# A change to a kernel

A Trainium2 kernel in raw Bass. Each change is traced through the code before it is run; then its result is given, and at the end why.

## The inputs

From the reference program:

~~~python
kernel_name = 'mk_decoder_preln_d1_seqx_r4_0b8399'
~~~

The reference program's inputs, by name, type and shape:

~~~text
x: float32 [4, 512, 512]
ctx_512: float32 [4, 64, 128]
L0_attn_mu_x: float32 [512]
L0_attn_Wx1: float32 [512, 160]
L0_attn_Wx2: float32 [5, 32, 512]
L0_attn_Wr: float32 [512, 256]
L0_attn_Ww1: float32 [512, 64]
L0_attn_Ww2: float32 [64, 256]
L0_attn_bw: float32 [256]
L0_attn_Wk: float32 [512, 256]
L0_attn_Wv: float32 [512, 512]
L0_attn_Wg: float32 [512, 512]
L0_attn_bonus: float32 [32, 8]
L0_attn_gn_w: float32 [16]
L0_attn_gn_b: float32 [16]
L0_attn_Wo: float32 [512, 512]
L0_xattn_Wq: float32 [2048, 512]
L0_xattn_w_kc_q: float32 [16, 128, 384]
L0_xattn_w_kc_kv: float32 [16, 128, 128]
L0_xattn_W_qr: float32 [16, 384, 64]
L0_xattn_W_kr: float32 [16, 128, 64]
L0_xattn_Wo: float32 [512, 2048]
L0_ffn_w_gate: float32 [2048, 512]
L0_ffn_w_up: float32 [2048, 512]
L0_ffn_w_down: float32 [512, 2048]
~~~

## The kernel

This version passes the check below. Parts that the changes do not touch are left out, as marked.

~~~python
from collections import namedtuple
from contextlib import ExitStack
import numpy as np
import concourse.bass as bass
from concourse import mybir
F32 = mybir.dt.float32
BF16 = mybir.dt.bfloat16
ACT = mybir.ActivationFunctionType
ALU = mybir.AluOpType
AX = mybir.AxisListType
P = 128
B, T, D = 4, 512, 512
KC = D // P
C = T // 2
CT = C // P
# ... lines 16 to 21 left out
NF = FF // P
NB = 8
MAGIC = 12582912.0
# ... lines 25 to 27 left out
def packing():
    widths = [
# ... lines 30 to 32 left out
        ("wk", KC * NH * HK), ("wr", KC * NH * HK), ("wv", KC * D), ("wg", KC * D), ("wo", KC * D),
# ... lines 34 to 43 left out
def psum_jobs():
# ... lines 45 to 50 left out
    back = [("xT", 0), ("xT", 1), ("sc", 0, 0), ("sc", 1, 0), ("sc", 0, 1), ("sc", 1, 1), ("at", 0, 0), ("at", 0, 1),
            ("at", 1, 0), ("at", 1, 1), ("xo", 0), ("xo", 1), ("qT", 0)]
# ... lines 53 to 60 left out
def decoder_layer(nc, x, ctx_t, ctx_roll, pack, pairs, ffn, out):
    COL, PACK_W = packing()
    ctx = ExitStack()
    with ctx:
# ... lines 65 to 69 left out
        wf = sb("wf", [P, 3, NF * D], BF16)
        gv = sb("gv", [P, 2, NPAIR // 2, KC * P])
        xin = [sb(f"xin{h}", [P, CT, D]) for h in range(2)]
        xs = sb("xs", [P, 2, CT, D])
# ... lines 74 to 86 left out
        wk, wr, wv, wg, wo = cst3("wk", KC), cst3("wr", KC), cst3("wv", KC), cst3("wg", KC), cst3("wo", KC)
# ... lines 88 to 92 left out
        RK = DE + 4 * XS
# ... lines 94 to 105 left out
        rT = area(RK, 512).rearrange("p (m t) -> p m t", m=2)
# ... lines 107 to 117 left out
        XN = XQ + 1024
# ... lines 119 to 129 left out
        xn2 = area(XN, 1024).rearrange("p (i n) -> p i n", i=CT)
        assert XN + 1024 <= 18980 + 2000, XN + 1024
        wf32 = wf[:].rearrange("p m n -> p (m n)").bitcast(F32)
# ... lines 133 to 135 left out
        assert 2 * PAIR_W + 4096 <= 3 * NF * D // 2
        gst = [gv[:, u, :, :] for u in range(2)]
        krd = [area(BK + 512 * u, 512).rearrange("p (b n) -> p b n", b=B) for u in range(2)]
        mp = [area(BK + 1024 + 256 * u, 256).rearrange("p (h n) -> p h n", h=2) for u in range(2)]
        qtr = [area(BK + 1536 + 512 * u, 512) for u in range(2)]
        ysb = [area(BK + 2560 + 1024 * u, 1024).rearrange("p (h n) -> p h n", h=2) for u in range(2)]
# ... lines 142 to 147 stand in the diff
            for n, w in PAIR_PARTS:
                if n == name:
                    return ring[u][:, at:at + w]
                at += w
        class Stat:
            def __init__(self, at):
# ... lines 154 to 156 left out
        sf, sk = Stat(0), Stat(32)
# ... lines 158 to 167 left out
        bank = [ctx.enter_context(nc.psum_tensor(f"bank{i}", [P, 512], F32)) for i in range(NB)]
        full = [sem(f"bank_full{i}") for i in range(NB)]
        freed = [sem(f"bank_freed{i}") for i in range(NB)]
        PLACE, USES, FIRST = {}, {}, {}
        before = [0] * NB
        phases = dict(zip(("pair", "weight", "front", "back"), psum_jobs()))
        for phase, times, lo, n_banks in (("pair", NPAIR // 2, 4, 4), ("weight", 3, 4, 4), ("front", NCH, 0, 4), ("back", NCH, 4, 4)):
            n = [0] * NB
            for j, name in enumerate(phases[phase]):
                k = lo + j % n_banks
# ... lines 178 to 182 left out
        def use(phase, step, *name):
            k, n = PLACE[(phase, *name)]
            before = step * USES[phase][k] + (FIRST[phase][k] + n)
            return Use(bank[k], full[k], freed[k], before, not (isinstance(before, int) and before == 0))
# ... lines 187 to 189 left out
        def read_out(phase, step, *name):
            job = use(phase, step, *name)
            return job.freed, job.before + 1
        names = ["const_in", "pack_in", "pack2_in", "ctx_in", "ring0_in", "ring1_in", "g_out0", "g_out1", "v_out0", "v_out1", "raw_in",
                 "x_in0", "x_in1", "g_in0", "g_in1", "v_in0", "v_in1", "y_out0", "y_out1",
                 "zeroed", "quant", "kv1_done", "kv_done", "prep", "asum_done", "wm_done", "wq_done", "gn2_done",
# ... lines 196 to 214 left out
        def _(sp):
            consts, early = COL["wx1"][0], COL["wr"][0]
            def load_x(b, h):
                sp.dma_start(xin[h][:], x[b, C * h:C * h + C, :].rearrange("(i p) n -> p i n", p=P)
                             ).then_inc(s[f"x_in{h}"], 16)
            sp.dma_start(wp[:, 0:consts], pack[:, 0:consts]).then_inc(s["const_in"], 16)
            sp.dma_start(cin[:, 0, :], ctx_t).then_inc(s["ctx_in"], 16)
            sp.dma_start(cin[:, 1, :], ctx_roll).then_inc(s["ctx_in"], 16)
            load_x(0, 0)
            sp.dma_start(ring[0], pairs[0]).then_inc(s["ring0_in"], 16)
            sp.dma_start(wp[:, consts:early], pack[:, consts:early]).then_inc(s["pack_in"], 16)
            sp.dma_start(ring[1], pairs[1]).then_inc(s["ring1_in"], 16)
            sp.dma_start(wp[:, early:PACK_W], pack[:, early:PACK_W]).then_inc(s["pack2_in"], 16)
            for h in range(2):
                sp.sem_inc(s[f"y_out{h}"], 1)
            def ship(pair):
                q, u = pair // 2, pair % 2
                for a in range(4):
                    sp.wait_ge(*read_out("pair", q, f"v{a // 2}{a % 2}", u))
                    sp.dma_start(vd[2 * (a % 2):2 * (a % 2) + 2, 64 * (a // 2):64 * (a // 2) + 64, pair, :],
                                 vst[u][:, a, :]).then_inc(s[f"v_out{u}"], 16)
                sp.wait_ge(*read_out("pair", q, "g3", u))
# ... lines 237 to 242 stand in the diff
                                 ).then_inc(s[f"g_in{k}"], 16)
            def repeat_values(n, units):
                for u in units:
                    m, vg = u // 4, u % 4
                    if u == 0:
                        sp.wait_ge(*read_out("front", n, "r"))
                    if u == 1:
                        sp.wait_ge(*filled("front", n, "g", 1))
                    if u >= 2:
                        sp.wait_ge(s["scanned"], 8 * n + u - 1)
                    for vv in range(4):
                        row = 64 * (vg % 2) + 16 * vv
                        sp.dma_start(vrep[u % 2][:, vv, :],
                                     vT[row:row + 16, 2 * m + vg // 2, :].unsqueeze(1).to_broadcast([16, HK, C])
                                     ).then_inc(s[f"vrep_in{u % 2}"], 16)
            def load_v(n, b, k):
                sp.wait_ge(*filled("back", n, "sc", 1, k))
                sp.dma_start(gv[:, k, :, :], vd[b, :, 4 * k:4 * k + 4, :]).then_inc(s[f"v_in{k}"], 16)
            def turn(scan, back, ahead):
                n, k = number(scan), number(back)
                if ahead and scan:
                    if back:
                        sp.wait_ge(*read_out("front", k, "wo", 1))
# ... lines 266 to 270 left out
                if scan:
                    repeat_values(n, range(4, 6))
                if back:
                    load_v(k, back[0], 1)
                if scan:
                    repeat_values(n, range(6, 8))
# ... lines 277 to 284 stand in the diff
                if not scan and not back:
                    for pair in range(NPAIR):
                        ship(pair)
                if ahead:
                    repeat_values(number(ahead), range(0, 2))
                if not scan and not back:
# ... lines 291 to 297 stand in the diff
                    sp.dma_start(out[b, C * h:C * h + C, :].rearrange("(i p) n -> p i n", p=P), xs[:, h, :, :]
                                 ).then_inc(s[f"y_out{h}"], 16)
            steps(sp, turn)
            for h in range(2):
                sp.wait_ge(s[f"y_out{h}"], 16 * B + 1)
        @block.tensor
        def _(pe):
            mm = nc.tensor.matmul
            def group(dst, pairs_, **kw):
                for n, (l, r) in enumerate(pairs_):
                    last = mm(dst, l, r, start=(n == 0), stop=(n == len(pairs_) - 1), **kw)
                return last
            def fold(pair):
# ... lines 311 to 398 left out
            def project(n, path, name, weight, j, tiles, width=P):
                i = PATHS.index(path) + 1
                if j == 0:
                    pe.wait_ge(s["mixed"], n * (2 * NPATH) + 2 * i)
                job = use("front", n, *name)
                if job.again:
                    pe.wait_ge(job.freed, job.before)
                ps, done = job.bank, job.full
                for a in range(tiles):
                    m = tiles * j + a
                    last = group(ps[0:width, C * a:C * a + C],
                                 [(weight[:, c, m * P:m * P + width], mix[i % 2][:, c, :]) for c in range(KC)])
                last.then_inc(done, 1)
# ... lines 412 to 420 left out
            def f_bonus(n):
                pe.wait_ge(s["rkb_done"], 2 * n + 2)
                job = use("front", n, "rkb")
                if job.again:
                    pe.wait_ge(job.freed, job.before)
                ps, done = job.bank, job.full
                for m in range(2):
                    last = mm(ps[:, C * m:C * m + C], rep, rkb[:, m, :], start=True, stop=True)
                last.then_inc(done, 1)
# ... lines 430 to 463 left out
            def f_out(n):
                pe.wait_ge(s["og_done"], n + 1)
                for i in range(CT):
                    job = use("front", n, "wo", i)
                    if job.again:
                        pe.wait_ge(job.freed, job.before)
                    ps, done = job.bank, job.full
                    group(ps[:], [(vT[:, c, i * P:i * P + P], wo[:, c, :]) for c in range(KC)]).then_inc(done, 1)
            def k_turn(n):
                for j in range(2):
                    job = use("back", n, "xT", j)
                    pe.wait_ge(job.freed, job.before)
                    ps, done = job.bank, job.full
                    for i in range(CT):
                        if j == 0:
                            pe.wait_ge(s["xn_b"], n * (2 * CT) + i + 1)
                        for a in range(2):
                            last = nc.tensor.transpose(ps[:, C * a + i * P:C * a + i * P + P],
                                                       xn2[:, i, (2 * j + a) * P:(2 * j + a) * P + P], ident)
                    last.then_inc(done, 1)
# ... lines 484 to 505 left out
            def k_attend(n, i):
# ... lines 507 to 510 left out
                job = use("back", n, "xo", i)
# ... lines 512 to 525 left out
            def k_gate_up(n, i, parts):
                for f in parts:
                    if (i, f) == (0, 0):
                        pe.wait_ge(*read_out("back", n, "qT", 0))
                    for m, name in ((0, "gate"), (1, "up")):
                        wx = wf[:, m, :].rearrange("p (c f) -> p c f", c=KC)
# ... lines 532 to 536 left out
            def k_hadamard(n, i):
# ... lines 538 to 552 left out
                        last = mm(ps[:, a * P:a * P + P], hT[:, j % 2, a * P:a * P + P], had, start=True, stop=True)
                    last.then_inc(done, 1)
                turned(0)
                turned(1)
                product(0)
                turned(2)
                product(1)
# ... lines 560 to 566 stand in the diff
                    pe.wait_ge(job.freed, job.before)
                    ps, done = job.bank, job.full
                    for a in range(8):
# ... lines 570 to 575 stand in the diff
                job = use("back", n, "dn", i)
                pe.wait_ge(job.freed, job.before)
                ps, done = job.bank, job.full
                group(ps[:], [(qT[:, f, :], wd[:, f, :]) for f in range(NF)]).then_inc(done, 1)
# ... lines 580 to 589 stand in the diff
                    f_reduce(n, range(0, 1))
                if back:
                    k_scores(k, 0, 1)
                if scan:
                    f_reduce(n, range(1, 2))
                if back:
                    k_scores(k, 1, 1)
# ... lines 597 to 600 left out
                if quantize_now:
# ... lines 602 to 611 left out
                if scan:
                    f_out(n)
                if fold_now:
                    fold(0)
                if ahead:
                    f_turn(p)
                if fold_now:
                    fold(1)
# ... lines 620 to 630 left out
                if fold_now:
                    fold(2)
                if ahead:
                    project(p, "w", ("w1",), ww1, 0, 1, GLO)
                    mus(p, "v")
                    project(p, "k", ("k",), wk, 0, 2)
                    f_decay(p)
                if fold_now:
                    fold(3)
                    pe.wait_ge(s["pack2_in"], 16)
                if quantize_now:
                    weight_total(1)
                if back:
                    k_hadamard(k, 0)
                if ahead:
                    mus(p, "r")
                if back:
                    k_gate_up(k, 1, range(0, 4))
# ... lines 649 to 678 stand in the diff
            steps(pe, turn)
        @block.scalar
        def _(act):
            f = nc.scalar.activation
            def fold(pair):
                q, u = pair // 2, pair % 2
# ... lines 685 to 698 left out
                    job = use("pair", q, f"y{h}", u)
                    act.wait_ge(job.full, job.before + 1)
                    ps, free = job.bank, job.freed
                    f(ysb[u][:, h, :], ps[:], ACT.Copy).then_inc(free, 1)
                job = use("pair", q, "qt", u)
                act.wait_ge(job.full, job.before + 1)
# ... lines 705 to 711 stand in the diff
                    f(mags, wraw[:, 1024 * c:1024 * c + 1024], ACT.Abs, accum_out=asum[:, c:c + 1]
                      ).then_inc(s["asum_done"], 1)
            def deviation(n, t, side, per, k):
                act.wait_ge(s[f"aggr_{side}"], 5 * (per * n + k) + 5)
                f(t.sd, t.mv[:, :, 3], ACT.Sqrt, bias=eps).then_inc(s[f"std_{side}"], 1)
            def normalised(n, t, side, per, k, src, dst):
                act.wait_ge(s[f"nmr_{side}"], per * n + k + 1)
                for i in range(CT):
                    f(dst[:, i, :], src[:, i, :], ACT.Identity, bias=t.nmr[:, i:i + 1],
                      scale=t.rstd[:, i:i + 1]).then_inc(s[f"xn_{side}"], 1)
# ... lines 722 to 743 left out
            def f_projected(n, name, dst, *j):
                job = use("front", n, name, *j)
                act.wait_ge(job.full, job.before + 1)
                ps, free = job.bank, job.freed
                f(two(dst), ps[:], ACT.Copy).then_inc(free, 1)
# ... lines 749 to 756 left out
            def f_gate(n, j):
                job = use("front", n, "g", j)
                act.wait_ge(job.full, job.before + 1)
                ps = job.bank
                if j == 0:
                    act.wait_ge(s["decayed"], n + 1)
                else:
                    act.wait_ge(*read_out("front", n, "g", 0))
                f(two(tmp), ps[:], ACT.Tanh, scale=0.5).then_inc(s["gtanh"], 1)
# ... lines 766 to 800 left out
            def k_round(n):
                act.wait_ge(s["small"], NSMALL * n + SMALL["qs"])
                for i in range(CT):
                    f(xn2[:, i, :], xn2[:, i, :], ACT.Identity, bias=magic, scale=qs[:, i:i + 1]).then_inc(s["qm_done"], 1)
# ... lines 805 to 809 left out
            def k_silu(n, i, parts):
                for j in parts:
# ... lines 812 to 819 left out
            def k_hadamard(n, i):
# ... lines 821 to 840 left out
            def k_round_y(n, i):
                act.wait_ge(s["small"], NSMALL * n + SMALL[f"ysc{i}"])
                f(yy, yy, ACT.Identity, bias=magic, scale=ysc[:, i:i + 1]).then_inc(s["yq_done"], 1)
            def k_y_turned(n, i):
                for k in range(2):
                    job = use("back", n, "yT", i, k)
                    act.wait_ge(job.full, job.before + 1)
                    ps, free = job.bank, job.freed
                    f(qT[:, 8 * k:8 * k + 8, :].rearrange("p f t -> p (f t)"), ps[:].bitcast(BF16), ACT.Copy).then_inc(free, 1)
# ... lines 850 to 855 stand in the diff
                if ahead:
# ... lines 857 to 864 stand in the diff
                    k_attn_turned(k, 1)
                if scan:
                    f_std(n)
                    f_affine(n)
                if ahead:
                    if scan:
                        act.wait_ge(s["og_done"], n + 1)
                    normalised(p, sf, "f", 1, 0, xin[ahead[1]], xn)
                if fold_now:
                    act.wait_ge(s["zeroed"], 2)
                    fold(0)
                if ahead:
                    f_turned(p)
                if fold_now:
                    fold(1)
                if back:
                    deviation(k, sk, "b", 2, 1)
                    normalised(k, sk, "b", 2, 1, xs[:, back[1], :, :], xn2)
# ... lines 883 to 889 left out
                if fold_now:
                    fold(2)
                if ahead:
                    f_tanh_w(p)
                    f_projected(p, "k", kT)
                    f_decay(p)
                if fold_now:
# ... lines 897 to 910 stand in the diff
                    fold(4)
                if back:
# ... lines 913 to 937 stand in the diff
            v = nc.vector
            v.memset(zx[:], 0.0).then_inc(s["zeroed"], 1)
            v.memset(wt[:], 0.0).then_inc(s["zeroed"], 1)
            ve.wait_ge(s["const_in"], 16)
            v.tensor_copy(identb[:, :], ident).then_inc(s["gn2_done"], 1)
            v.tensor_scalar(gnw2[:, 0:2 * KC], wp[:, COL["gnw"][0]:COL["gnb"][1]], 0.5, None, ALU.mult).then_inc(s["gn2_done"], 1)
# ... lines 944 to 949 left out
            v.tensor_tensor(kvT, kv1, kv2, ALU.add).then_inc(s["kv_done"], 1)
            def fold(pair):
                q, u = pair // 2, pair % 2
                for a in range(4):
                    job = use("pair", q, f"v{a // 2}{a % 2}", u)
                    ve.wait_ge(job.full, job.before + 1)
                    ps, free = job.bank, job.freed
                    if a == 0 and q > 0:
                        ve.wait_ge(s[f"v_out{u}"], 64 * q)
                    v.tensor_copy(vst[u][:, a, :], ps[:]).then_inc(free, 1)
                for c in range(KC):
                    job = use("pair", q, f"g{c}", u)
                    ve.wait_ge(job.full, job.before + 1)
                    ps, free = job.bank, job.freed
# ... lines 964 to 971 stand in the diff
                v.tensor_reduce(am[:, 0:1], ps[:, 0:8], AX.X, ALU.add).then_inc(free, 1)
                ve.wait_ge(*read_out("weight", m, "wsum"))
# ... lines 974 to 994 stand in the diff
                ve.wait_ge(s[f"stats_{side}"], CT * (per * n + k + 1))
                v.tensor_tensor(mdif, me, mo, ALU.subtract).then_inc(q, 1)
                v.tensor_tensor(csum, ce, co, ALU.add).then_inc(q, 1)
                v.tensor_tensor(msum, me, mo, ALU.add).then_inc(q, 1)
                ve.wait_ge(s[f"aggr_{side}"], 5 * (per * n + k) + 1)
                v.scalar_tensor_tensor(mdif, mdif, 0.25, mdif, ALU.mult, ALU.mult).then_inc(q, 1)
                ve.wait_ge(s[f"aggr_{side}"], 5 * (per * n + k) + 4)
                v.scalar_tensor_tensor(var, csum, 1.0 / D, mdif, ALU.mult, ALU.add).then_inc(q, 1)
            def scale_shift(n, t, side, per, k):
                ve.wait_ge(s[f"std_{side}"], per * n + k + 1)
                v.reciprocal(t.rstd, t.sd).then_inc(s[f"rstd_{side}"], 1)
                ve.wait_ge(s[f"rstd_{side}"], per * n + k + 1)
                v.scalar_tensor_tensor(t.nmr, t.mv[:, :, 0], -0.5, t.rstd, ALU.mult, ALU.mult).then_inc(s[f"nmr_{side}"], 1)
            def f_edge(n, b, h):
                if h == 0:
                    v.memset(xT[:, :, 0:1], 0.0).then_inc(s["edge"], 1)
                else:
                    ve.wait_ge(s["kept"], b + 1)
                    v.tensor_copy(xT[:, :, 0], xlast[:, :]).then_inc(s["edge"], 1)
            def f_xz(n, b, h):
                for c in range(KC):
                    if c == 0:
                        ve.wait_ge(s["delta_done"], n + 1)
                    v.scalar_tensor_tensor(mix[0][:, c, :], delta[:, c, 1:C + 1], cst("mu")[:, c:c + 1],
                                           xT[:, c, 1:C + 1], ALU.mult, ALU.add).then_inc(s["xz_done"], 1)
# ... lines 1020 to 1037 left out
            def f_bonus(n):
                ve.wait_ge(*read_out("front", n, "r"))
                for m in range(2):
                    v.scalar_tensor_tensor(rkb[:, m, :], rT[:, m, :], cst("bonus")[:, m:m + 1], kT[:, m, :],
                                           ALU.mult, ALU.mult).then_inc(s["rkb_done"], 1)
            def f_gate(n, j):
                job = use("front", n, "g", j)
                ve.wait_ge(job.full, job.before + 1)
                ps, free = job.bank, job.freed
                ve.wait_ge(s["gtanh"], 2 * n + j + 1)
                v.scalar_tensor_tensor(gT[:, 2 * j:2 * j + 2, :].rearrange("p a t -> p (a t)"),
                                       tmp.rearrange("p a t -> p (a t)"), 1.0, ps[:], ALU.add, ALU.mult
                                       ).then_inc(free, 1)
            def f_scan(n, b, h, units):
                for u in units:
# ... lines 1053 to 1073 left out
                    for vv in range(4):
                        last = v.tensor_tensor_scan(S[:, vv, 1:C + 1], dT[:, m, :], vrep[u % 2][:, vv, :], S[:, vv, 0:1],
                                                    ALU.mult, ALU.add)
                    last.then_inc(s["scanned"], 1)
                    ve.wait_ge(s["scanned"], 8 * n + u + 1)
                    v.tensor_tensor(S[:, :, 0:C], S[:, :, 0:C], rT[:, m, :].unsqueeze(1).to_broadcast([P, 4, C]), ALU.mult
# ... lines 1080 to 1082 left out
            def f_sums(n):
# ... lines 1084 to 1091 left out
                for m in range(2):
# ... lines 1093 to 1100 left out
                    v.tensor_tensor(o, o, ps[:], ALU.add).then_inc(free, 1)
# ... lines 1102 to 1119 left out
            def f_out(n, b, h):
                ve.wait_ge(s[f"y_out{h}"], 16 * b + 1)
                for i in range(CT):
                    job = use("front", n, "wo", i)
                    ve.wait_ge(job.full, job.before + 1)
                    ps, free = job.bank, job.freed
                    v.tensor_tensor(xs[:, h, i, :], xin[h][:, i, :], ps[:], ALU.add).then_inc(free, 1)
# ... lines 1127 to 1132 left out
                v.tensor_reduce(mx[:, q, :], p3, AX.X, ALU.max).then_inc(s["mx_done"], 1)
                ve.wait_ge(s["mx_done"], 4 * n + q + 1)
                v.tensor_tensor(et[i][:, 512 * k:512 * k + 512].rearrange("p (h l) -> p h l", h=8), p3,
                                mx[:, q, :].unsqueeze(2).to_broadcast([P, 8, XL]), ALU.subtract).then_inc(free, 1)
            def k_sums(n, i):
                ve.wait_ge(s["exp_done"], 4 * n + CT + i + 1)
                v.tensor_reduce(sm[:, i, :], et[i].rearrange("p (h l) -> p h l", h=XH), AX.X, ALU.add
# ... lines 1140 to 1151 stand in the diff
                count[0] += 1
                if name:
                    assert SMALL[name] == count[0], (name, count[0])
                ve.wait_ge(s["small"], NSMALL * n + count[0])
            def k_scales(n):
                count[0] = 0
                ve.wait_ge(s["xn_b"], n * (2 * CT) + 2 * CT)
                small(n, v.tensor_reduce(am, xn2, AX.X, ALU.max, apply_absolute_value=True))
# ... lines 1160 to 1165 left out
            def k_round(n):
                for i in range(CT):
                    ve.wait_ge(s["qm_done"], CT * n + i + 1)
                    v.tensor_scalar(xq[:, i, :], xn2[:, i, :], -MAGIC, QB - 1.0, ALU.add, ALU.min).then_inc(s["xq_done"], 1)
            def k_gated(n, i, parts):
                for j in parts:
# ... lines 1172 to 1178 left out
            def k_butterfly(n, i, k):
                width = P * (8 >> k)
                if k > 0:
                    ve.wait_ge(s["bsum"], n * (4 * CT) + 4 * i + k)
                    ve.wait_ge(s["bdiff"], n * (4 * CT) + 4 * i + k)
                else:
                    ve.wait_ge(*read_out("back", n, "up", i, 3))
                    if i == 1:
                        ve.wait_ge(s["qb_done"], CT * n + 1)
                src = hh[k % 2].rearrange("p (g a t) -> p g a t", a=2, t=width)
                dst = hh[1 - k % 2].rearrange("p (g a t) -> p g a t", a=2, t=width)
                v.tensor_tensor(dst[:, :, 0, :], src[:, :, 0, :], src[:, :, 1, :], ALU.add).then_inc(s["bsum"], 1)
            def k_scale_y(n, i):
                count[0] = 7 + 5 * i
                ve.wait_ge(*read_out("back", n, "y", i, 3))
                yi = yam[:, i:i + 1]
                small(n, v.tensor_reduce(yi, yy, AX.X, ALU.max, apply_absolute_value=True))
                small(n, v.tensor_scalar(tc[:, i:i + 1], yi, yf[:, i:i + 1], EPS, ALU.mult, ALU.max))
                small(n, v.reciprocal(yi, tc[:, i:i + 1]))
                small(n, v.tensor_scalar(ysc[:, i:i + 1], yi, yf[:, i:i + 1], QB, ALU.mult, ALU.mult), f"ysc{i}")
                small(n, v.tensor_scalar(yfac[:, i:i + 1], tc[:, i:i + 1], wm[:, 2:3], 1.0 / QB, ALU.mult, ALU.mult))
            def k_round_y(n, i):
                ve.wait_ge(s["yq_done"], CT * n + i + 1)
                if i == 1:
                    ve.wait_ge(*filled("back", n, "yT", 0, 1))
                v.tensor_scalar(qb, yy, -MAGIC, QB - 1.0, ALU.add, ALU.min).then_inc(s["qb_done"], 1)
            def k_out(n, h, i):
# ... lines 1206 to 1208 left out
                v.scalar_tensor_tensor(xs[:, h, i, :], ps[:], yfac[:, i:i + 1], xs[:, h, i, :], ALU.mult,
                                       ALU.add).then_inc(free, 1)
            def turn(scan, back, ahead):
                n, k, p = number(scan), number(back), number(ahead)
                fold_now, quantize_now = not scan and not back, scan and not back
                if back:
                    hk = back[1]
# ... lines 1216 to 1235 left out
                    k_sums(k, 0)
                if scan:
                    f_scan(n, b, h, range(6, 7))
                if back:
                    k_sums(k, 1)
                if scan:
# ... lines 1242 to 1271 stand in the diff
                    fold(1)
                if back:
                    k_gated(k, 0, range(0, 4))
                    k_butterfly(k, 0, 0)
                if ahead:
                    blend(p, "w")
                if back:
                    k_butterfly(k, 0, 1)
                if ahead:
                    blend(p, "k")
                if fold_now:
                    fold(2)
                if back:
                    k_butterfly(k, 0, 2)
# ... lines 1286 to 1292 stand in the diff
                    blend(p, "v")
# ... lines 1294 to 1306 stand in the diff
                    k_gated(k, 1, range(2, 4))
                    for stage in range(4):
                        k_butterfly(k, 1, stage)
                    k_out(k, hk, 0)
                if fold_now:
                    fold(4)
                if ahead:
# ... lines 1314 to 1336 stand in the diff
            g = nc.gpsimd
            for u in range(2):
                g.memset(krd[u], 0.0).then_inc(s["prep"], 1)
                g.memset(mp[u], 0.0).then_inc(s["prep"], 1)
            def f_delta(n):
                for j in range(2):
# ... lines 1343 to 1345 left out
            def add_x(n, path):
                i = PATHS.index(path) + 1
                for j in range(2):
                    gp.wait_ge(*read_out("front", n, "mu", path, j))
                    a = mix[i % 2][:, 2 * j:2 * j + 2, :]
                    g.tensor_tensor(a, a, xT[:, 2 * j:2 * j + 2, 1:C + 1], ALU.add).then_inc(s["mixed"], 1)
# ... lines 1352 to 1368 left out
            def k_butterfly(n, i, k):
                width = P * (8 >> k)
                if k > 0:
                    gp.wait_ge(s["bsum"], n * (4 * CT) + 4 * i + k)
                    gp.wait_ge(s["bdiff"], n * (4 * CT) + 4 * i + k)
                else:
                    gp.wait_ge(*read_out("back", n, "up", i, 3))
                    if i == 1:
                        gp.wait_ge(s["qb_done"], CT * n + 1)
                src = hh[k % 2].rearrange("p (g a t) -> p g a t", a=2, t=width)
                dst = hh[1 - k % 2].rearrange("p (g a t) -> p g a t", a=2, t=width)
                g.tensor_tensor(dst[:, :, 1, :], src[:, :, 0, :], src[:, :, 1, :], ALU.subtract).then_inc(s["bdiff"], 1)
            def turn(scan, back, ahead):
# ... lines 1382 to 1394 left out
                if back:
                    k_butterfly(k, 0, 0)
                if ahead:
                    add_x(p, "w")
                if back:
                    k_butterfly(k, 0, 1)
                if ahead:
                    add_x(p, "k")
                if back:
                    k_butterfly(k, 0, 2)
                    k_butterfly(k, 0, 3)
# ... lines 1406 to 1408 left out
                if back:
                    for stage in range(4):
                        k_butterfly(k, 1, stage)
# ... lines 1412 to 1433 left out
def _layouts(inp):
    COL, PACK_W = packing()
# ... lines 1436 to 1443 left out
    def put(name, a):
        lo, hi = COL[name]
        pack[:a.shape[0], lo:hi] = a
    put("ident", np.eye(P, dtype=np.float32))
    for name, val in (("eps", EPS), ("magic", MAGIC)):
# ... lines 1449 to 1462 left out
    lo = COL["wx2"][0]
    for n in range(NPATH):
        k = n // 4
        pack[RLO * (n % 4):RLO * (n % 4) + RLO, lo + k * D:lo + (k + 1) * D] = A["Wx2"][n]
# ... lines 1467 to 1469 left out
    put("wr", rows(A["Wr"]))
    put("wv", rows(A["Wv"][:, perm]))
    put("wg", rows(A["Wg"][:, perm]))
# ... lines 1473 to 1488 left out
    out = {"x": inp["x"], "ctx_t": ctx_t, "ctx_roll": np.roll(ctx_t, XC // 2, axis=0), "pack": pack, "pairs": pairs,
           "ffn": np.stack([gate, up, down])}
# ... lines 1491 to 1504 left out
~~~

## The check

Each version is built for the chip and then run in the instruction-level simulator with its race detector on. The run must end, and the outputs must be finite and agree with the reference within bounds. A version can fail by a data race, a semaphore race, a deadlock, NaN or inf, wrong values, a read of memory that it has not written, or a refusal by the build. The simulator fills memory that was never written with NaN and refuses most reads of bytes that still belong to an earlier tile.

## Change 1, to the kernel above

~~~diff
--- before.py
+++ after.py
@@ -142,6 +142,7 @@
         kvT, kv1, kv2 = (area(BK + 4608 + B * XL * a, B * XL) for a in range(3))
         cin = area(BK + 5376, 2 * B * XL).rearrange("p (a n) -> p a n", a=2)
         wraw = area(BK, 8192)
+        thirds = [(0, 3072), (3072, 6144), (6144, 8192)]
         mags = area(BK + 8192, 1024)
         def part(u, name):
             at = 0
@@ -237,6 +238,11 @@
                 if pair + 2 < NPAIR:
                     sp.dma_start(ring[u], pairs[pair + 2]).then_inc(s[f"ring{u}_in"], 16)
                 sp.dma_start(gd[:, pair, :, :].rearrange("b p n -> p b n"), gst[u]).then_inc(s[f"g_out{u}"], 16)
+            def load_matrix(m):
+                for c, (lo, hi) in enumerate(thirds):
+                    if m > 0:
+                        sp.wait_ge(s["wq_done"], 3 * m - 2 + c)
+                    sp.dma_start(wraw[:, lo:hi], ffn[m, :, lo:hi]).then_inc(s["raw_in"], 16)
             def load_g(b):
                 for k in range(2):
                     sp.dma_start(gv[:, k, :, :], gd[b, 4 * k:4 * k + 4, :, :].rearrange("h p n -> p h n")
@@ -277,8 +283,7 @@
                 if scan and not back:
                     load_g(0)
                     for m in range(1, 3):
-                        sp.wait_ge(s["wq_done"], m)
-                        sp.dma_start(wraw, ffn[m]).then_inc(s["raw_in"], 16)
+                        load_matrix(m)
                 if back and scan:
                     sp.wait_ge(*filled("back", k, "xo", 1))
                     load_g(scan[0])
@@ -291,7 +296,7 @@
                     for u in range(2):
                         sp.wait_ge(s[f"v_out{u}"], 64 * (NPAIR // 2))
                         sp.wait_ge(s[f"g_out{u}"], 16 * (NPAIR // 2))
-                    sp.dma_start(wraw, ffn[0]).then_inc(s["raw_in"], 16)
+                    load_matrix(0)
                 if back:
                     b, h = back
                     sp.wait_ge(*read_out("back", k, "dn", 1))
@@ -560,7 +565,7 @@
                 turned(3)
                 product(2)
                 product(3)
-            def k_down(n, i):
+            def k_y_turned(n, i):
                 pe.wait_ge(s["qb_done"], CT * n + i + 1)
                 for k in range(2):
                     job = use("back", n, "yT", i, k)
@@ -570,6 +575,7 @@
                         last = nc.tensor.transpose(ps[:].bitcast(BF16)[:, a * P:a * P + P],
                                                    qb[:, (8 * k + a) * P:(8 * k + a) * P + P], identb[:, :])
                     last.then_inc(done, 1)
+            def k_down(n, i):
                 wd = wf[:, 2, :].rearrange("p (f o) -> p f o", f=NF)
                 for k in range(2):
                     pe.wait_ge(*read_out("back", n, "yT", i, k))
@@ -580,10 +586,11 @@
             def turn(scan, back, ahead):
                 n, k, p = number(scan), number(back), number(ahead)
                 fold_now, quantize_now = not scan and not back, scan and not back
+                if back:
+                    k_turn(k)
                 if scan:
                     f_bonus(n)
                 if back:
-                    k_turn(k)
                     k_scores(k, 0, 0)
                     k_scores(k, 1, 0)
                 if scan:
@@ -649,30 +656,35 @@
                 if ahead:
                     project(p, "v", ("v", 0), wv, 0, 2)
                 if back:
+                    k_y_turned(k, 0)
+                if fold_now:
+                    fold(4)
+                if ahead:
+                    project(p, "v", ("v", 1), wv, 1, 2)
+                if back:
                     k_down(k, 0)
-                if fold_now:
-                    fold(4)
-                if ahead:
-                    project(p, "v", ("v", 1), wv, 1, 2)
+                if ahead:
                     mus(p, "g")
                 if fold_now:
                     fold(5)
+                if back:
+                    k_hadamard(k, 1)
+                if ahead:
+                    project(p, "r", ("r",), wr, 0, 2)
+                if fold_now:
+                    fold(6)
+                if ahead:
+                    project(p, "g", ("g", 0), wg, 0, 2)
+                if fold_now:
+                    fold(7)
+                if back:
+                    k_y_turned(k, 1)
+                if ahead:
+                    project(p, "g", ("g", 1), wg, 1, 2)
                 if quantize_now:
                     weight_total(2)
                 if back:
-                    k_hadamard(k, 1)
-                if ahead:
-                    project(p, "r", ("r",), wr, 0, 2)
-                if fold_now:
-                    fold(6)
-                if ahead:
-                    project(p, "g", ("g", 0), wg, 0, 2)
-                if fold_now:
-                    fold(7)
-                if back:
                     k_down(k, 1)
-                if ahead:
-                    project(p, "g", ("g", 1), wg, 1, 2)
             pe.wait_ge(s["const_in"], 16)
             pe.wait_ge(s["gn2_done"], 2)
             pe.wait_ge(s["kv_done"], 1)
@@ -705,7 +717,7 @@
                 ps, free = job.bank, job.freed
                 f(qtr[u], ps[:], ACT.Copy).then_inc(free, 1)
             def magnitudes(m):
-                act.wait_ge(s["raw_in"], 16 * m + 16)
+                act.wait_ge(s["raw_in"], 48 * m + 48)
                 for c in range(8):
                     if c > 0:
                         act.wait_ge(s["asum_done"], 8 * m + c)
@@ -850,6 +862,8 @@
             def turn(scan, back, ahead):
                 n, k, p = number(scan), number(back), number(ahead)
                 fold_now, quantize_now = not scan and not back, scan and not back
+                if quantize_now:
+                    magnitudes(0)
                 if back:
                     k_turned(k)
                     k_exp(k)
@@ -857,8 +871,6 @@
                     deviation(p, sf, "f", 1, 0)
                 if back:
                     k_attn_turned(k, 0)
-                if quantize_now:
-                    magnitudes(0)
                 if scan:
                     f_square(n)
                 if back:
@@ -897,14 +909,14 @@
                     fold(3)
                 if quantize_now:
                     magnitudes(1)
-                if scan:
-                    deviation(n, sk, "b", 2, 0)
-                    normalised(n, sk, "b", 2, 0, xs[:, scan[1], :, :], xn2)
                 if back:
                     k_hadamard(k, 0)
                     k_silu(k, 1, range(0, 2))
                     k_round_y(k, 0)
                     k_silu(k, 1, range(2, 4))
+                if scan:
+                    deviation(n, sk, "b", 2, 0)
+                    normalised(n, sk, "b", 2, 0, xs[:, scan[1], :, :], xn2)
                 if ahead:
                     f_projected(p, "v", vT[:, 0:2, :], 0)
                 if fold_now:
@@ -913,25 +925,27 @@
                     k_y_turned(k, 0)
                 if ahead:
                     f_projected(p, "v", vT[:, 2:4, :], 1)
+                if fold_now:
+                    fold(5)
+                if back:
+                    k_hadamard(k, 1)
+                if ahead:
+                    f_projected(p, "r", rT)
+                if fold_now:
+                    fold(6)
+                if back:
+                    k_round_y(k, 1)
+                if ahead:
+                    f_gate(p, 0)
+                if fold_now:
+                    fold(7)
+                if back:
+                    k_y_turned(k, 1)
+                if ahead:
+                    f_gate(p, 1)
                 if quantize_now:
                     magnitudes(2)
-                if fold_now:
-                    fold(5)
-                if back:
-                    k_hadamard(k, 1)
-                if ahead:
-                    f_projected(p, "r", rT)
-                if fold_now:
-                    fold(6)
-                if ahead:
-                    f_gate(p, 0)
-                if fold_now:
-                    fold(7)
-                if back:
-                    k_round_y(k, 1)
-                    k_y_turned(k, 1)
-                if ahead:
-                    f_gate(p, 1)
+                    act.wait_ge(s["wq_done"], 9)
             steps(act, turn)
         @block.vector
         def _(ve):
@@ -964,8 +978,7 @@
                     if c == 0 and q > 0:
                         ve.wait_ge(s[f"g_out{u}"], 16 * q)
                     v.tensor_copy(gst[u][:, :, c * P:c * P + P], ps[:].rearrange("p (b n) -> p b n", b=B)).then_inc(free, 1)
-            thirds = [(0, 3072), (3072, 6144), (6144, 8192)]
-            def quantize(m):
+            def total(m):
                 job = use("weight", m, "wsum")
                 ve.wait_ge(job.full, job.before + 1)
                 ps, free = job.bank, job.freed
@@ -974,21 +987,20 @@
                 v.tensor_scalar(wm[:, m:m + 1], am[:, 0:1], EPS, None, ALU.max).then_inc(s["wm_done"], 1)
                 ve.wait_ge(s["wm_done"], m + 1)
                 v.reciprocal(wrs[:, m:m + 1], wm[:, m:m + 1]).then_inc(s["quant"], 1)
-                ve.wait_ge(s["quant"], 9 * m + 1)
-                for lo, hi in thirds:
+            def quantize(m, parts):
+                for c in parts:
+                    lo, hi = thirds[c]
                     a = wraw[:, lo:hi]
+                    ve.wait_ge(s["quant"], 7 * m + 2 * c + 1)
                     v.tensor_scalar(a, a, wrs[:, m:m + 1], MAGIC, ALU.mult, ALU.add).then_inc(s["quant"], 1)
-                for c, (lo, hi) in enumerate(thirds):
-                    a = wraw[:, lo:hi]
-                    ve.wait_ge(s["quant"], 9 * m + 2 + c)
+                    ve.wait_ge(s["quant"], 7 * m + 2 * c + 2)
                     v.tensor_scalar(a, a, MAGIC + 1.0, MAGIC - 1.0, ALU.min, ALU.max).then_inc(s["quant"], 1)
-                for c, (lo, hi) in enumerate(thirds):
-                    ve.wait_ge(s["quant"], 9 * m + 5 + c)
-                    v.tensor_scalar(wf[:, m, lo:hi], wraw[:, lo:hi], -MAGIC, None, ALU.add
-                                    ).then_inc(s["wq_done"] if c == 2 else s["quant"], 1)
-            def stats(n, t, side, per, k, src):
-                for i in range(CT):
+                    ve.wait_ge(s["quant"], 7 * m + 2 * c + 3)
+                    v.tensor_scalar(wf[:, m, lo:hi], a, -MAGIC, None, ALU.add).then_inc(s["wq_done"], 1)
+            def moments(t, side, src, tiles):
+                for i in tiles:
                     v.bn_stats(t.bst[:, i, :], src[:, i, :]).then_inc(s[f"stats_{side}"], 1)
+            def joined(n, t, side, per, k):
                 me, ce, mo, co = (t.bst[:, :, a] for a in (1, 2, 4, 5))
                 msum, mdif, csum, var = (t.mv[:, :, a] for a in range(4))
                 q = s[f"aggr_{side}"]
@@ -1140,12 +1152,13 @@
                                 ).then_inc(s["sum_done"], 1)
                 ve.wait_ge(s["sum_done"], CT * n + i + 1)
                 v.reciprocal(sm[:, i, :], sm[:, i, :]).then_inc(s["rc_done"], 1)
-            def k_cross_out(n, h):
-                for i in range(CT):
-                    job = use("back", n, "xo", i)
-                    ve.wait_ge(job.full, job.before + 1)
-                    ps, free = job.bank, job.freed
-                    v.tensor_tensor(xs[:, h, i, :], xs[:, h, i, :], ps[:], ALU.add).then_inc(free, 1)
+            def k_cross_out(n, h, i):
+                job = use("back", n, "xo", i)
+                ve.wait_ge(job.full, job.before + 1)
+                ps, free = job.bank, job.freed
+                v.tensor_tensor(xs[:, h, i, :], xs[:, h, i, :], ps[:], ALU.add).then_inc(free, 1)
+                ve.wait_ge(*read_out("back", n, "xo", i))
+                moments(sk, "b", xs[:, h, :, :], range(i, i + 1))
             count = [0]
             def small(n, ins, name=None):
                 ins.then_inc(s["small"], 1)
@@ -1242,30 +1255,33 @@
                     f_scan(n, b, h, range(7, 8))
                 if ahead:
                     ve.wait_ge(s[f"x_in{ahead[1]}"], 16 * ahead[0] + 16)
-                    stats(p, sf, "f", 1, 0, xin[ahead[1]])
+                    moments(sf, "f", xin[ahead[1]], range(CT))
+                    joined(p, sf, "f", 1, 0)
                     scale_shift(p, sf, "f", 1, 0)
                 if scan:
                     f_sums(n)
                     f_center(n)
                 if quantize_now:
-                    quantize(0)
+                    total(0)
+                    quantize(0, range(0, 1))
+                if back:
+                    k_cross_out(k, hk, 0)
                 if scan:
                     f_scaled(n)
-                if back:
-                    k_cross_out(k, hk)
-                    for i in range(CT):
-                        ve.wait_ge(*read_out("back", k, "xo", i))
-                    stats(k, sk, "b", 2, 1, xs[:, hk, :, :])
+                if ahead:
+                    f_edge(p, *ahead)
+                if quantize_now:
+                    quantize(0, range(1, 3))
                 if fold_now:
                     fold(0)
-                if ahead:
-                    f_edge(p, *ahead)
-                if scan:
-                    f_out(n, b, h)
-                if back:
+                if back:
+                    k_cross_out(k, hk, 1)
+                    joined(k, sk, "b", 2, 1)
                     scale_shift(k, sk, "b", 2, 1)
                     k_scales(k)
                     k_round(k)
+                if scan:
+                    f_out(n, b, h)
                 if ahead:
                     f_xz(p, *ahead)
                 if fold_now:
@@ -1286,7 +1302,8 @@
                 if scan:
                     for i in range(CT):
                         ve.wait_ge(*read_out("front", n, "wo", i))
-                    stats(n, sk, "b", 2, 0, xs[:, h, :, :])
+                    moments(sk, "b", xs[:, h, :, :], range(CT))
+                    joined(n, sk, "b", 2, 0)
                 if back:
                     k_butterfly(k, 0, 3)
                 if ahead:
@@ -1294,13 +1311,16 @@
                 if fold_now:
                     fold(3)
                 if quantize_now:
-                    quantize(1)
+                    total(1)
+                    quantize(1, range(0, 2))
                 if scan:
                     scale_shift(n, sk, "b", 2, 0)
                 if back:
                     k_scale_y(k, 0)
                 if ahead:
                     blend(p, "r")
+                if quantize_now:
+                    quantize(1, range(2, 3))
                 if back:
                     k_gated(k, 1, range(0, 2))
                     k_round_y(k, 0)
@@ -1314,23 +1334,25 @@
                     blend(p, "g")
                 if fold_now:
                     fold(5)
+                if back:
+                    k_scale_y(k, 1)
+                if ahead:
+                    f_bonus(p)
+                if fold_now:
+                    fold(6)
+                if back:
+                    k_round_y(k, 1)
+                if ahead:
+                    f_gate(p, 0)
+                if fold_now:
+                    fold(7)
+                if ahead:
+                    f_gate(p, 1)
                 if quantize_now:
-                    quantize(2)
-                if back:
-                    k_scale_y(k, 1)
-                if ahead:
-                    f_bonus(p)
-                if fold_now:
-                    fold(6)
-                if ahead:
-                    f_gate(p, 0)
-                if fold_now:
-                    fold(7)
-                if back:
-                    k_round_y(k, 1)
+                    total(2)
+                    quantize(2, range(3))
+                if back:
                     k_out(k, hk, 1)
-                if ahead:
-                    f_gate(p, 1)
             steps(ve, turn)
         @block.gpsimd
         def _(gp):
~~~

### Trace

1. The diff in order.
- Setup: `thirds` moves up to kernel scope, with slices of `wraw`.
- SP: `load_matrix(m)` makes three DMAs into `wraw`, each waiting on `wq_done` and adding 16 to `raw_in`. It replaces the whole-matrix loads for m = 0, 1, 2.
- PE: `k_down` is split into `k_y_turned` and `k_down`. `k_turn(k)` goes ahead of `f_bonus(n)`. `weight_total(2)`, `k_hadamard(k, 1)`, `k_down` and the r/g projections are reordered (banks 4-7 for back and weight, 0-3 for front).
- ACT: the threshold in `magnitudes` becomes `48 * m + 48`. `magnitudes(0)` moves to the front of the turn. `deviation(n, sk, "b", 2, 0)` and its `normalised` move behind `k_hadamard(k, 0)`, `k_silu`, `k_round_y(k, 0)`. `magnitudes(2)` moves to the end, with a wait for `wq_done` 9.
- DVE: `quantize` is split into `total` and `quantize(m, parts)`. `stats` is split into `moments` and `joined`. `k_cross_out` works per tile. `f_out`, `k_scale_y(k, 1)`, `k_round_y(k, 1)`, `f_gate` and `total(2)` are reordered.

2. Loads of `wraw`. For m = 1 the waits are `3 * m - 2 + c` = 1, 2, 3; for m = 2 they are 4, 5, 6. The line `v.tensor_scalar(wf[:, m, lo:hi], a, -MAGIC, ...).then_inc(s["wq_done"], 1)` gives three per matrix, so value 1 is third 0 of matrix 0, the slice about to be overwritten, and value 6 is third 2 of matrix 1. Each load waits for the last reader of its own slice. Closed.

3. Can `raw_in` reach a threshold through the wrong DMA? Three DMAs share the semaphore in flight, and the Trainium skill's DMA page warns that partial counts from two DMAs can mix. ACT waits only for 48, 96 and 144. The value 48 is every increment issued for m = 0. Matrix 1 cannot start before `wq_done` 1, which follows `total(0)` and therefore `magnitudes(0)`. Matrix 2 starts only after `wq_done` 4, which lies behind the 96 wait. Every wait needs the full sum of what was issued, so the shared semaphore is sound.

4. `quant` arithmetic. `total(m)` adds 1 and each third adds 2, so 7 per matrix. For m = 0: c = 0 waits 1, raises to 2, waits 2, raises to 3, waits 3. Then c = 1 waits 3, c = 2 waits 5 and ends at 7. `total(1)` raises to 8, and `7 * 1 + 0 + 1` = 8. For m = 2 and c = 2 the waits are 19, 20, 21, with 21 the final value. Each dependent DVE operation has its wait. Closed.

5. The quantising turn (scan n = 0, ahead p = 1, no back). `magnitudes(0)` needs `raw_in` 48, issued in the previous turn after the `v_out` and `g_out` waits. `magnitudes(1)` needs `wq_done` 3, from `quantize(0, range(1, 3))`, ahead of `total(1)` on DVE. `magnitudes(2)` needs `wq_done` 6, from `quantize(1, range(2, 3))`, ahead of the gates. ACT gets there after `f_gate(p, 1)`. PE runs `weight_total(2)` after `project(p, "g", ("g", 1), ...)`, and DVE runs `total(2)` after `f_gate(p, 1)`. All three engines share that order. In this turn `deviation(0, sk, ...)` on ACT follows `magnitudes(1)`. DVE issues `joined(0, ...)` before `total(1)` and `scale_shift(0, ...)` after it, so ACT has `aggr_b` 5 available and DVE then receives `std_b` 1. No stall is visible here.

6. PE `k_turn(k)` ahead of `f_bonus(n)`. The old order put it behind `rkb_done`, which DVE raises after `quantize(2)`. Could ACT's `k_turned(0)` now overwrite bytes that `quantize(2)` still uses? The addition `act.wait_ge(s["wq_done"], 9)` holds ACT until the last third of matrix 2 is done (3 × 3 = 9), and `k_turned(0)` is in the next ACT turn. Closed by that line.

7. ACT move of `deviation(n, sk, "b", 2, 0)`, for the first turn with both scan and back: n = 1, k = 0. The new ACT order is `k_hadamard(0, 0)`, `k_silu(0, 1, range(0, 2))`, `k_round_y(0, 0)`, `k_silu(0, 1, range(2, 4))`, then `deviation(1, sk, "b", 2, 0)`. The DVE order there is `scale_shift(n, sk, "b", 2, 0)` and then `k_scale_y(k, 0)`; the diff leaves both in that order.
Does DVE pass `scale_shift` before ACT gets to `deviation`? It begins `ve.wait_ge(s[f"std_{side}"], per * n + k + 1)`, which is 2·1 + 0 + 1 = 3. `std_b` is raised by `deviation` on side b: by (0, 0) in the quantising turn for 1, and by (0, 1) earlier in this turn for 2. The third increment is `deviation(1, sk, "b", 2, 0)`, now behind `k_round_y(0, 0)`.
Does ACT pass `k_round_y(0, 0)`? It begins `act.wait_ge(s["small"], NSMALL * n + SMALL["ysc0"])` with n = 0. `k_scale_y` starts with `count[0] = 7 + 5 * i`, and its fourth `small` call is named `ysc0`; the assertion makes `SMALL["ysc0"]` 11. `k_scales(0)` leaves the count at 7. Values 8 to 11 come from `k_scale_y(0, 0)`, behind DVE's stalled `scale_shift`.
ACT needs `small` 11 from DVE, and DVE needs `std_b` 3 from ACT. The Trainium skill's PSUM page calls both engines' queues strict FIFO, so neither can take the later instruction first. The cycle holds on every schedule.

8. Did the old order avoid it? There `deviation(n, ...)` preceded `k_hadamard(k, 0)`. It needed `aggr_b` 5·2 + 5 = 15 from DVE's `joined(1, ...)`, before `scale_shift`. DVE then got `std_b` 3 and went on to `k_scale_y(0, 0)`. The cycle is created by the ACT move.

9. Remaining places. `k_cross_out` waits on its own `read_out` before `moments`, and the two tiles give `stats_b` its 2 before `joined`. DVE `f_out(n)` now comes after `k_scales(k)`, which waits for ACT's `xn_b`; whether PE's `f_turn(p)` needs a bank that `f_out` frees is in left-out lines and is not decided. The PE split of `k_down` keeps the `read_out` wait for `yT` before the down matmuls. `k_y_turned(k, 1)` follows `k_down(k, 0)`, so `qT` is rewritten only after its reads are issued and `yT` 1 is filled.

10. Weighing. The loads, counters and quantising turn hold. The ACT/DVE cycle of step 7 is certain in the first turn that has scan and back together, before any output block of the back phase is finished. The forecast is a hang: ACT held at `k_round_y(0, 0)`, DVE at `scale_shift(1, ...)`.

Verdict before the run: it deadlocks (chance of passing: 2 in 100).

### Result

The version deadlocked.

~~~text
DeadlockException: Deadlock detected!
simulate(): machine quiescent with 18 timeline(s) still parked — deadlock:
  Core 0: DVE waits for ACT, ACT waits for DVE.
  The program has branches, so an instruction said to be still to come may never run.
  Core 0: DVE is stuck at I-5149 (Reciprocal, kernel.py:1017): std_b (Sem152) is 2 and must be >= 3. ACT 
~~~

## Trying a fix

Step 7 found this fault: DVE's `Reciprocal` I-5149 is `scale_shift(1, ...)`, with `std_b` at 2, needing 3. The message is cut at ACT, likely in `k_round_y(0, 0)`. `scale_shift` must follow DVE's work for ACT's delayed `deviation`; moving it keeps the ACT reordering.

~~~diff
--- before.py
+++ after.py
@@ -1314,6 +1314,4 @@
                     total(1)
                     quantize(1, range(0, 2))
-                if scan:
-                    scale_shift(n, sk, "b", 2, 0)
                 if back:
                     k_scale_y(k, 0)
@@ -1326,4 +1324,7 @@
                     k_round_y(k, 0)
                     k_gated(k, 1, range(2, 4))
+                if scan:
+                    scale_shift(n, sk, "b", 2, 0)
+                if back:
                     for stage in range(4):
                         k_butterfly(k, 1, stage)
~~~

DVE now supplies `k_scale_y(k, 0)` and the gated products before it waits for `std_b`; ACT reaches `deviation` after those same jobs, and `normalised` then gets `nmr_b`. No count changes. In the quantising turn `scale_shift` follows the last third of matrix 1, which does not need ACT's `normalised`. The remaining risk is a bank wait or an aliased buffer in left-out lines, or a later fault this hang hid; a pass is more likely. Chance of passing: 82 in 100.

The patched version passed the check.

The run confirms that the moved `scale_shift` ends the hang and leaves the outputs within bounds; the patched version was not run on a chip. The patch cures the fault and keeps ACT's reordering. It also moves `scale_shift` in the quantising turn, which had no cycle: there it now follows `blend(p, "r")` and the last third of matrix 1.

## Why change 1 failed

The rule comes from the code: on each engine a wait stood before the increment that the other needed, and the Trainium skill's PSUM page gives both queues as strict FIFO. Before the change, ACT's `deviation(n, sk, "b", 2, 0)` stood ahead of `k_hadamard(k, 0)` and needed only the work of `stats(n, sk, "b", 2, 0, ...)`, which DVE issued earlier. A chip would hang on the same waits (not run).

The trace in hindsight. Step 7 decided it, and step 4 holds. The printed message does not show ACT's own wait; its place in `k_round_y(0, 0)` is read from the code, and the bodies of ACT's `k_hadamard` and `k_silu` before it are left out. Step 8 is right about the order and the count, but names `joined(1, ...)` for the old code, where `stats` did that work. One phrase in step 1 is false: it says that each DMA of `load_matrix` waits on `wq_done`, but `if m > 0:` leaves the three loads of matrix 0 without that wait. Nothing later in the trace rests on it. Step 9's doubt, whether PE's `f_turn(p)` needs a bank that the later `f_out` frees, rested on left-out lines; the patched version leaves `f_out` where the change put it and ends, so that order does not hang. Step 7's claim that `k_scales(0)` leaves the count at 7 was read from `count[0] = 7 + 5 * i`, since part of `k_scales` is left out; the cycle needs only that the count is below 11 there.

To carry over. When a block moves behind another on one in-order engine, list the waits it now stands behind, and check that no engine supplying them waits earlier, directly or through another engine, for an increment inside the moved block. Check this for each kind of turn in which both blocks run.
